# Clearing of the aggregation buffer and the order of the opening loads in the node phase

A Trainium2 kernel in raw Bass, reviewed for correctness before it was run.

## The reference

~~~python
import numpy as np
import jax
import jax.numpy as jnp
def _softmax(x, axis=-1):
    return jax.nn.softmax(x, axis=axis)
def _gelu(x):
    return jax.nn.gelu(x, approximate=True)
def _silu(x):
    return jax.nn.silu(x)
def _sigmoid(x):
    return jax.nn.sigmoid(x)
def _layernorm(x, axis=-1, eps=1e-05):
    m = jnp.mean(x, axis=axis, keepdims=True)
    v = jnp.var(x, axis=axis, keepdims=True)
    return (x - m) / jnp.sqrt(v + eps)
def _scatter_add(tgt, idx, src, axis=0):
    return tgt.at[idx].add(src)
def _segment_sum(src, seg, n):
    return jax.ops.segment_sum(src, seg, n)
kernel_name = 'mk_gnn_preln_d1_gnn_r32_4bff94'
def setup_inputs(seed: int=0):
    np.random.seed(seed)
    _w = jnp.asarray
    def _rec_inputs():
        import jax
        import jax.numpy as jnp
        _gk = jax.random.key(seed)
        x = -1.686e-05 + 1 * jax.random.normal(jax.random.fold_in(_gk, 1), (3125, 160), jnp.float32)
        _s = jax.random.randint(jax.random.fold_in(_gk, 2), (25000,), 0, 3125, jnp.int32)
        _d = jax.random.randint(jax.random.fold_in(_gk, 3), (25000,), 0, 3125, jnp.int32)
        _loop = jnp.arange(3125, dtype=jnp.int32)
        src = jnp.concatenate([_s, _d, _loop])
        dst = jnp.concatenate([_d, _s, _loop])
        _o = jnp.argsort(dst, stable=True)
        src = src[_o]
        dst = dst[_o]
        edge_attr_4 = -0.000107899 + 1.00008 * jax.random.normal(jax.random.fold_in(_gk, 11), (53125, 4), jnp.float32)
        edge_attr_8 = jax.random.uniform(jax.random.fold_in(_gk, 12), (53125, 8), jnp.float32, 0.0, 1)
        return (x, src, dst, edge_attr_4, edge_attr_8)
    x, src, dst, edge_attr_4, edge_attr_8 = _rec_inputs()
    def _L0_gnn_setup():
        import jax, jax.numpy as jnp
        import numpy as np
        N = 50000
        E = 25000
        MUL0 = 64
        MUL1 = 32
        NB = 8
        HID = 64
        WNUM = MUL0 + MUL0 + MUL1 + MUL1
        D_IN = MUL0 + 3 * MUL1
        AVG_DEG = E / N
        key = jax.random.key(seed)
        ks = jax.random.split(key, 16)
        p = lambda i, s: jax.random.normal(ks[i], s, jnp.float32)
        return {'node_features': p(0, (N, D_IN)), 'edge_sh': p(1, (E, 4)), 'edge_embed': jax.random.uniform(ks[2], (E, NB), jnp.float32), 'W1_s': p(3, (MUL0, MUL0)), 'W1_v': p(4, (MUL1, MUL1)), 'fc_w1': p(5, (NB, HID)), 'fc_b1': jnp.zeros((HID,), jnp.float32), 'fc_w2': p(6, (HID, WNUM)) * 0.1, 'fc_b2': jnp.zeros((WNUM,), jnp.float32), 'W2_s': p(7, (96, 96)), 'W2_v': p(8, (96, MUL1)), 'Wsc_s': p(9, (MUL0, 96)), 'Wsc_v': p(10, (MUL1, MUL1)), 'edge_index': jax.random.randint(ks[11], (2, E), 0, N)}
    _L0_gnn_all = _L0_gnn_setup()
    _L0_gnn_in = {k: v for k, v in _L0_gnn_all.items() if k in ('W1_s', 'W1_v', 'fc_w1', 'fc_b1', 'fc_w2', 'fc_b2', 'W2_s', 'W2_v', 'Wsc_s', 'Wsc_v')}
    del _L0_gnn_all
    return {'x': x, 'src': src, 'dst': dst, 'edge_attr_4': edge_attr_4, 'edge_attr_8': edge_attr_8, 'L0_gnn_W1_s': _L0_gnn_in['W1_s'], 'L0_gnn_W1_v': _L0_gnn_in['W1_v'], 'L0_gnn_fc_w1': _L0_gnn_in['fc_w1'], 'L0_gnn_fc_b1': _L0_gnn_in['fc_b1'], 'L0_gnn_fc_w2': _L0_gnn_in['fc_w2'], 'L0_gnn_fc_b2': _L0_gnn_in['fc_b2'], 'L0_gnn_W2_s': _L0_gnn_in['W2_s'], 'L0_gnn_W2_v': _L0_gnn_in['W2_v'], 'L0_gnn_Wsc_s': _L0_gnn_in['Wsc_s'], 'L0_gnn_Wsc_v': _L0_gnn_in['Wsc_v']}
def reference(x, src, dst, edge_attr_4, edge_attr_8, L0_gnn_W1_s, L0_gnn_W1_v, L0_gnn_fc_w1, L0_gnn_fc_b1, L0_gnn_fc_w2, L0_gnn_fc_b2, L0_gnn_W2_s, L0_gnn_W2_v, L0_gnn_Wsc_s, L0_gnn_Wsc_v):
    import jax
    import jax.numpy as jnp
    def _L0_gnn_ref(node_features, edge_sh, edge_embed, W1_s, W1_v, fc_w1, fc_b1, fc_w2, fc_b2, W2_s, W2_v, Wsc_s, Wsc_v, edge_index):
        import jax, jax.numpy as jnp
        import numpy as np
        N = 50000
        E = 25000
        MUL0 = 64
        MUL1 = 32
        NB = 8
        HID = 64
        WNUM = MUL0 + MUL0 + MUL1 + MUL1
        D_IN = MUL0 + 3 * MUL1
        AVG_DEG = E / N
        n = node_features.shape[0]
        s = node_features[:, :MUL0]
        v = node_features[:, MUL0:].reshape(n, MUL1, 3)
        xs = s @ W1_s / np.sqrt(MUL0)
        xv = jnp.einsum('nmc,mk->nkc', v, W1_v) / np.sqrt(MUL1)
        src, dst = (edge_index[0], edge_index[1])
        sh0 = edge_sh[:, 0]
        sh1 = edge_sh[:, 1:4]
        w = jax.nn.silu(edge_embed @ fc_w1 + fc_b1) @ fc_w2 + fc_b2
        w_ss = w[:, :MUL0]
        w_sv = w[:, MUL0:2 * MUL0]
        w_vs = w[:, 2 * MUL0:2 * MUL0 + MUL1]
        w_vv = w[:, 2 * MUL0 + MUL1:]
        xs_e = xs[src]
        xv_e = xv[src]
        m0_a = w_ss * xs_e * sh0[:, None]
        m1_a = (w_sv * xs_e)[:, :, None] * sh1[:, None, :]
        m1_b = w_vs[:, :, None] * xv_e * sh0[:, None, None]
        m0_b = w_vv * jnp.einsum('emc,ec->em', xv_e, sh1) / np.sqrt(3.0)
        msg = jnp.concatenate([m0_a, m0_b, m1_a.reshape(-1, MUL0 * 3), m1_b.reshape(-1, MUL1 * 3)], axis=1)
        agg = jax.ops.segment_sum(msg, dst, num_segments=n) / np.sqrt(AVG_DEG)
        agg_s = agg[:, :96]
        agg_v = agg[:, 96:].reshape(n, 96, 3)
        out_s = agg_s @ W2_s / np.sqrt(96.0)
        out_v = jnp.einsum('nmc,mk->nkc', agg_v, W2_v) / np.sqrt(96.0)
        out_s = out_s + s @ Wsc_s / np.sqrt(MUL0)
        out_v = out_v + jnp.einsum('nmc,mk->nkc', v, Wsc_v) / np.sqrt(MUL1)
        scalars = jax.nn.silu(out_s[:, :MUL0])
        gates = jax.nn.silu(out_s[:, MUL0:MUL0 + MUL1])
        gated = out_v * gates[:, :, None]
        feats = jnp.concatenate([scalars, gated.reshape(n, MUL1 * 3)], axis=1)
        return node_features + feats
    edge_index = jnp.stack([src, dst])
    h = jnp.maximum(_layernorm(x, axis=-1), 0.0)
    x = x + _L0_gnn_ref(h, edge_attr_4, edge_attr_8, L0_gnn_W1_s, L0_gnn_W1_v, L0_gnn_fc_w1, L0_gnn_fc_b1, L0_gnn_fc_w2, L0_gnn_fc_b2, L0_gnn_W2_s, L0_gnn_W2_v, L0_gnn_Wsc_s, L0_gnn_Wsc_v, edge_index)
    return x
_drawn_inputs = setup_inputs
def setup_inputs(seed=0):
    import zlib
    import numpy as np
    out = dict(_drawn_inputs(seed))
    spreads = {'L0_gnn_fc_b1': (0.0, 0.1), 'L0_gnn_fc_b2': (0.0, 0.1)}
    factors = {}
    for name, (base, spread) in spreads.items():
        noise = np.random.default_rng([zlib.crc32(name.encode()), seed]).standard_normal(out[name].shape)
        drawn = base * np.exp(spread * noise) if base else spread * noise
        out[name] = jnp.asarray(drawn.astype(out[name].dtype))
    for name, factor in factors.items():
        out[name] = (out[name] * factor).astype(out[name].dtype)
    return out
~~~

## The kernel before

This version passed the check below.

~~~python
from contextlib import ExitStack
import concourse.bass as bass
from concourse import mybir
F32 = mybir.dt.float32
I32 = mybir.dt.int32
ALU = mybir.AluOpType
ACT = mybir.ActivationFunctionType
AX = mybir.AxisListType
N = 3125
E = 53125
D = 160
S0, V0, NC = 64, 32, 3
VD = V0 * NC
NB, HID, WN = 8, 64, 192
TE = 128
QT = 4
NQ = -(-E // (TE * QT))
NT = NQ * QT
EP = NT * TE
SLOTS = 4
NI = NQ // SLOTS
WIN = 16
AC = 3
NTN = 125
NN = N // NTN
WIDE = 112
G = 5
NG = NN // G
LEAD = 3
EPS = 1e-5
ZERO_POOL = 4500
WARM_NODES = 17
WARM = 14
assert NI * SLOTS == NQ and NN * NTN == N and NG * G == NN and NI - LEAD == NN - 2
def build(nc, x, src_t, dst_t, dst_q, sh_t, emb_t, w1s, w1v, fc1, fb1, fc2, fb2, w2s, w2v, wscs, wscv, out):
    ctx = ExitStack()
    with ctx:
        def sb(name, shape, dt=F32):
            return ctx.enter_context(nc.sbuf_tensor(name, shape, dt))
        def sem(name):
            return ctx.enter_context(nc.semaphore(name))
        x_flat = sb("x_sb", [NTN, NN * D])
        z_flat = sb("z_sb", [NTN, NN * D])
        hT_flat = sb("hT", [VD, NN * 2 * NTN])
        x_sb = x_flat.rearrange("p (t d) -> p t d", d=D)
        z_sb = z_flat.rearrange("p (t d) -> p t d", d=D)
        hT = hT_flat.rearrange("p (t a n) -> p t a n", a=2, n=NTN)
        wo0 = sb("wo0", [128, 96 + V0])
        wo1 = sb("wo1", [128, 2 * V0])
        wo2 = sb("wo2", [128, 2 * V0])
        w_s = sb("w_s", [VD, 96 + S0])
        w_v = sb("w_v", [VD, 2, NC, V0])
        fc1_sb = sb("fc1_sb", [128, HID])
        emb = sb("emb", [128, SLOTS, QT * TE])
        fb1_sb = sb("fb1_sb", [HID, 1])
        fc2_sb = sb("fc2_sb", [128, WN])
        src_sb = sb("src_sb", [128, NT], I32)
        dstrel = sb("dstrel", [128, NT + QT])
        sh_sb = sb("sh_sb", [128, NT + QT, 4])
        iota = sb("iota", [128, WIN, 4])
        base = sb("base", [1, NT])
        base_i = sb("base_i", [1, NT], I32)
        widest_i = sb("widest_i", [1, 1], I32)
        agg = sb("agg", [128, (N + WIN) * AC])
        ps = ctx.enter_context(nc.psum_tensor("ps", [128, 8, 512], F32))
        table = nc.dram_tensor("table", [N, D], F32, kind="Internal").ap()
        dmin_d = nc.dram_tensor("dmin_d", [NQ, QT], F32, kind="Internal").ap()
        spread_d = nc.dram_tensor("spread_d", [NQ, QT], F32, kind="Internal").ap()
        agg_v = agg[:, 0:N * AC].rearrange("p (n c) -> p n c", c=AC)
        xv = x.rearrange("(t p) d -> p t d", p=NTN)
        tablev = table.rearrange("(t p) d -> p t d", p=NTN)
        def vec(ap):
            return ap.rearrange("p (m c) -> p c m", c=NC)
        hid = sb("hid", [128, 2, QT * TE])
        tmp = ctx.enter_context(ExitStack())
        def sbt(name, shape, dt=F32):
            return tmp.enter_context(nc.sbuf_tensor(name, shape, dt))
        ident = sbt("ident", [128, 128])
        zero = sbt("zero", [128, 1])
        eps = sbt("eps", [NTN, 1])
        root = sbt("root", [NTN, 1])
        prod = sbt("prod", [NTN, NN, D])
        stats = sbt("stats", [NTN, NN, 6])
        meanvar = sbt("meanvar", [NTN, NN, 2])
        rstd = sbt("rstd", [NTN, NN])
        nmr = sbt("nmr", [NTN, NN])
        w_v_in = sbt("w_v_in", [VD, 2, V0])
        own_c = sbt("own_c", [VD, NC])
        dst_sb = sbt("dst_sb", [128, NT], I32)
        minb = sbt("minb", [128, NT])
        dq = sbt("dq", [NQ, QT, TE], I32)
        dmin = sbt("dmin", [NQ, QT])
        dmax = sbt("dmax", [NQ, QT])
        spread = sbt("spread", [NQ, QT])
        qrow = sbt("qrow", [NQ, 1])
        early = sbt("early", [NQ, QT])
        spreadrow = sbt("spreadrow", [1, NT])
        widest = sbt("widest", [1, 1])
        s_x = [sem(f"s_x{g}") for g in range(NG)]
        s_idx, s_dq, s_wn, s_wo, s_oz = (sem("s_" + n) for n in ("idx", "dq", "wn", "wo", "oz"))
        s_pz, s_ident, s_iota, s_agg, s_zero = (sem("s_" + n) for n in ("pz", "ident", "iota", "agg", "zero"))
        s_stat, s_std, s_rstd, s_z, s_hT, s_hTsb = (sem("s_" + n) for n in ("stat", "std", "rstd", "z", "hT", "hTsb"))
        s_tstat = sem("s_tstat")
        s_prod, s_sb, s_tabw, s_scaled, s_dve = (
            sem("s_" + n) for n in ("prod", "sb", "tabw", "scaled", "dve"))
        s_mm, s_mmout, s_mmb, s_spread = (sem("s_" + n) for n in ("mm", "mmout", "mmb", "spread"))
        node_loads = [
            (w_s[0:S0, 0:96], wscs), (w_s[0:S0, 96:160], w1s),
            (w_v_in[:, 0, :], w1v.unsqueeze(1).broadcast_to([V0, NC, V0])),
            (w_v_in[:, 1, :], wscv.unsqueeze(1).broadcast_to([V0, NC, V0])),
        ]
        other_loads = [
            (fc1_sb[0:NB, :], fc1), (fb1_sb[:, :], fb1), (fc2_sb[0:HID, :], fc2), (fc2_sb[HID:HID + 1, :], fb2),
            (wo0[0:96, 0:96], w2s), (wo0[96:128, 96:128], w2v[S0:96, :]),
            (wo1[0:64, 0:V0], w2v[0:S0, :]), (wo1[64:128, V0:2 * V0], w2v[0:S0, :]),
            (wo2[0:64, V0:2 * V0], w2v[0:S0, :]), (wo2[64:96, 0:V0], w2v[S0:96, :]),
            (wo2[96:128, V0:2 * V0], w2v[S0:96, :]),
        ]
        stores = [(0, 6, 3), (6, 12, 6), (12, 18, 9), (18, 22, 11), (22, NN, 13)]
        TABLE_IN = 32 * len(stores)
        def hT_ps(t):
            return ps[0:VD, t % 4, 0:2 * NTN].rearrange("p (a n) -> p a n", a=2)
        def prod_ps(t):
            return ps[0:NTN, 4 + (t // 2) % 4, D * (t % 2):D * (t % 2) + D]
        def pair_ps(k):
            return ps[0:NTN, 4 + k % 4, 0:2 * D].rearrange("p (t d) -> p t d", d=D)
        with nc.Block() as block:
            @block.sync
            def _(sp):
                for g in range(NG):
                    for lo, hi in ((0, WIDE), (WIDE, NTN)):
                        sp.dma_start(x_sb[lo:hi, g * G:g * G + G, :], xv[lo:hi, g * G:g * G + G, :]).then_inc(s_x[g], 16)
                sp.dma_start(src_sb[:, :], src_t).then_inc(s_idx, 16)
                sp.dma_start(dst_sb[:, :], dst_t).then_inc(s_idx, 16)
                sp.dma_start(sh_sb[:, :, :], sh_t).then_inc(s_idx, 16)
                sp.wait_ge(s_oz, 1)
                for dst, w in other_loads:
                    sp.dma_start(dst, w).then_inc(s_wo, 16)
                for t0, t1, pairs in stores:
                    sp.wait_ge(s_sb, pairs)
                    for lo, hi in ((0, WIDE), (WIDE, NTN)):
                        sp.dma_start(tablev[lo:hi, t0:t1, :], prod[lo:hi, t0:t1, :]).then_inc(s_tabw, 16)
            @block.gpsimd
            def _(pool):
                nc.gpsimd.memset(ident[:, :], 0.0).then_inc(s_ident, 1)
                pool.wait_ge(s_ident, 1)
                nc.gpsimd.affine_select(out=ident[:, :], in_=ident[:, :], compare_op=ALU.not_equal, fill=1.0, base=0,
                                        pattern=[[-1, 128]], channel_multiplier=1).then_inc(s_ident, 1)
                nc.gpsimd.iota(qrow[:, :], pattern=[[0, 1]], base=0, channel_multiplier=NTN,
                               allow_small_or_imprecise_dtypes=True).then_inc(s_iota, 1)
                nc.gpsimd.memset(fc1_sb[:, :], 0.0)
                nc.gpsimd.memset(fc2_sb[:, :], 0.0)
                nc.gpsimd.memset(wo0[:, :], 0.0)
                nc.gpsimd.memset(wo1[:, :], 0.0)
                nc.gpsimd.memset(wo2[:, :], 0.0).then_inc(s_oz, 1)
                nc.gpsimd.memset(dstrel[:, NT:], 0.0)
                nc.gpsimd.iota(iota[:, :, :], pattern=[[1, WIN], [0, 4]], base=0, channel_multiplier=0,
                               allow_small_or_imprecise_dtypes=True).then_inc(s_iota, 1)
                nc.gpsimd.memset(hid[:, :, :], 1.0).then_inc(s_agg, 1)
                nc.gpsimd.memset(emb[:, :, :], 0.0).then_inc(s_agg, 1)
                pool.wait_ge(s_mm, 1)
                nc.gpsimd.dma_start(dmin_d, dmin[:, :]).then_inc(s_mmout, 16)
                nc.gpsimd.dma_start(spread_d, spread[:, :]).then_inc(s_mmout, 16)
                pool.wait_ge(s_mmout, 32)
                flat = dmin_d.rearrange("q t -> (q t)").unsqueeze(0)
                nc.gpsimd.dma_start(minb[:, :], flat.broadcast_to([128, NT])).then_inc(s_mmb, 16)
                nc.gpsimd.dma_start(base[:, :], flat).then_inc(s_mmb, 16)
                nc.gpsimd.dma_start(spreadrow[:, :], spread_d.rearrange("q t -> (q t)").unsqueeze(0)).then_inc(
                    s_mmb, 16)
                pool.wait_ge(s_spread, 1)
                nc.gpsimd.memset(agg[:, 0:ZERO_POOL], 0.0).then_inc(s_agg, 1)
                pool.wait_ge(s_iota, 2)
                pool.wait_ge(s_agg, 4)
            @block.scalar
            def _(act):
                act.dma_start(dq[:, :, :], dst_q).then_inc(s_dq, 16)
                for dst, w in node_loads:
                    act.dma_start(dst, w).then_inc(s_wn, 16)
                def h_columns(t):
                    act.wait_ge(s_hT, t + 1)
                    nc.scalar.activation(hT[:, t, :, :], hT_ps(t), ACT.Relu).then_inc(s_hTsb, 1)
                def products(k):
                    t1 = min(2 * k + 2, NN)
                    act.wait_ge(s_prod, t1)
                    nc.scalar.copy(prod[:, 2 * k:t1, :], pair_ps(k)[:, 0:t1 - 2 * k, :]).then_inc(s_sb, 1)
                def clear(lo, hi):
                    nc.scalar.copy(agg[:, lo:hi], zero[:, 0:1].broadcast_to([128, hi - lo])).then_inc(s_agg, 1)
                def std(g):
                    act.wait_ge(s_stat, g + 1)
                    sl = slice(g * G, g * G + G)
                    nc.scalar.activation(rstd[:, sl], meanvar[:, sl, 1], ACT.Sqrt, bias=eps[:, 0:1]).then_inc(s_std, 1)
                act.wait_ge(s_zero, 2)
                nc.scalar.activation(root[:, :], eps[:, :], ACT.Sqrt)
                std(0)
                for t in range(NN):
                    h_columns(t)
                    if t % G == 1 and t // G + 1 < NG:
                        std(t // G + 1)
                    if t % 2 == 1 and t >= 3:
                        products((t - 3) // 2)
                for k in range((NN - 3) // 2, (NN + 1) // 2):
                    products(k)
                clear(ZERO_POOL, (N + WIN) * AC)
                act.wait_ge(s_agg, 4)
            @block.vector
            def _(dve):
                chain = [0]
                def link(ins):
                    chain[0] += 1
                    ins.then_inc(s_dve, 1)
                    dve.wait_ge(s_dve, chain[0])
                def tile_stats(g):
                    dve.wait_ge(s_x[g], 32)
                    for t in range(g * G, g * G + G):
                        nc.vector.bn_stats(stats[:, t, :], x_sb[:, t, :]).then_inc(s_tstat, 1)
                def mean_and_variance(g):
                    dve.wait_ge(s_tstat, g * G + G)
                    for t in range(g * G, g * G + G):
                        ins = nc.vector.bn_aggr(meanvar[:, t, :], stats[:, t, :])
                    ins.then_inc(s_stat, 1)
                def scale_and_bias(g):
                    sl = slice(g * G, g * G + G)
                    dve.wait_ge(s_std, g + 1)
                    link(nc.vector.reciprocal(rstd[:, sl], rstd[:, sl]))
                    nc.vector.scalar_tensor_tensor(nmr[:, sl], meanvar[:, sl, 0], -1.0, rstd[:, sl],
                                                   ALU.mult, ALU.mult).then_inc(s_rstd, 1)
                    dve.wait_ge(s_rstd, g + 1)
                def normalised(g):
                    for t in range(g * G, g * G + G):
                        nc.vector.tensor_scalar(z_sb[:, t, :], x_sb[:, t, :], rstd[:, t:t + 1], nmr[:, t:t + 1],
                                                ALU.mult, ALU.add).then_inc(s_z, 1)
                def minima():
                    dve.wait_ge(s_dq, 16)
                    dve.wait_ge(s_iota, 1)
                    nc.vector.tensor_reduce(dmax[:, :], dq[:, :, :], AX.X, ALU.max)
                    link(nc.vector.tensor_reduce(dmin[:, :], dq[:, :, :], AX.X, ALU.min))
                    link(nc.vector.scalar_tensor_tensor(early[:, :], dmin[:, :], -float(SLOTS),
                                                        qrow[:, :].broadcast_to([NQ, QT]), ALU.mult, ALU.add))
                    nc.vector.tensor_tensor(spread[:, :], dmax[:, :], dmin[:, :], ALU.subtract)
                    link(nc.vector.tensor_scalar(early[:, :], early[:, :], float(NTN * (SLOTS * (LEAD - 1) - 2)), float(WIN),
                                                 ALU.is_gt, ALU.mult))
                    nc.vector.tensor_tensor(spread[:, :], spread[:, :], early[:, :], ALU.add).then_inc(s_mm, 1)
                def node_weights():
                    dve.wait_ge(s_wn, 16 * len(node_loads))
                    nc.vector.tensor_scalar_mul(w_s[0:S0, :], w_s[0:S0, :], a)
                    for k in range(2):
                        ins = nc.vector.scalar_tensor_tensor(
                            w_v[:, k, :, :], w_v_in[:, k, :].unsqueeze(1).broadcast_to([VD, NC, V0]), b,
                            own_c[:, :].unsqueeze(2).broadcast_to([VD, NC, V0]), ALU.mult, ALU.mult)
                    ins.then_inc(s_scaled, 1)
                def output_weights():
                    dve.wait_ge(s_wo, 16 * len(other_loads))
                    for ap, k in ((wo0[0:64, :], c), (wo0[64:96, :], c * 3.0 ** -0.5), (wo0[96:128, :], c), (wo1[:, :], c),
                                  (wo2[:, :], c)):
                        nc.vector.tensor_scalar_mul(ap, ap, k)
                def windows():
                    dve.wait_ge(s_idx, 48)
                    dve.wait_ge(s_mmb, 48)
                    link(nc.vector.scalar_tensor_tensor(dstrel[:, 0:NT], dst_sb[:, :], float(WIN), minb[:, :],
                                                        ALU.add, ALU.subtract))
                    nc.vector.tensor_scalar_add(base[:, :], base[:, :], -float(WIN))
                    link(nc.vector.tensor_reduce(widest[:, :], spreadrow[:, :], AX.X, ALU.max))
                    nc.vector.tensor_scalar_add(widest_i[:, :], widest[:, :], 1.0).then_inc(s_spread, 1)
                    dve.wait_ge(s_spread, 1)
                nc.vector.memset(zero[:, :], 0.0).then_inc(s_zero, 1)
                nc.vector.memset(eps[:, :], EPS).then_inc(s_zero, 1)
                nc.vector.memset(ps[64:96, 0:4, 0:2 * NTN], 0.0).then_inc(s_pz, 1)
                nc.vector.memset(w_s[S0:VD, :], 0.0)
                a, b, c = S0 ** -0.5, V0 ** -0.5, (2.0 / 96.0) ** 0.5
                dve.wait_ge(s_ident, 2)
                link(nc.vector.tensor_reduce(own_c[:, :], ident[0:VD, 0:VD].rearrange("p (m c) -> p c m", c=NC),
                                             AX.X, ALU.add))
                tile_stats(0)
                mean_and_variance(0)
                scale_and_bias(0)
                normalised(0)
                node_weights()
                tile_stats(1)
                mean_and_variance(1)
                for g in range(1, NG):
                    if g + 1 < NG:
                        tile_stats(g + 1)
                    scale_and_bias(g)
                    normalised(g)
                    if g + 1 < NG:
                        mean_and_variance(g + 1)
                    if g == 1:
                        minima()
                output_weights()
                windows()
            @block.tensor
            def _(pe):
                pe.wait_ge(s_ident, 2)
                for _ in range(WARM_NODES):
                    nc.tensor.matmul(ps[:, 7, 0:128], ident[:, :], ident[:, :], start=True, stop=True)
                pe.wait_ge(s_pz, 1)
                for t in range(NN + 2):
                    if t < NN:
                        pe.wait_ge(s_z, t + 1)
                        if t >= 4:
                            pe.wait_ge(s_hTsb, t - 3)
                        nc.tensor.transpose(hT_ps(t)[0:S0, 0, :], z_sb[:, t, 0:S0], ident[0:NTN, 0:NTN])
                        nc.tensor.transpose(hT_ps(t)[:, 1, :], z_sb[:, t, S0:D],
                                            ident[0:NTN, 0:NTN]).then_inc(s_hT, 1)
                    if t >= 2:
                        u = t - 2
                        if u == 0:
                            pe.wait_ge(s_scaled, 1)
                        pe.wait_ge(s_hTsb, u + 1)
                        if u >= 8:
                            pe.wait_ge(s_sb, u // 2 - 3)
                        nc.tensor.matmul(prod_ps(u)[:, 0:S0], hT[:, u, 0, :], w_s[:, 96:96 + S0],
                                         start=True, stop=True)
                        nc.tensor.matmul(prod_ps(u)[:, S0:D], hT[:, u, 1, :], w_v[:, 0, :, :].rearrange("p c k -> p (c k)"),
                                         start=True, stop=True).then_inc(s_prod, 1)
        tmp.close()
        gath = sb("gath", [128, SLOTS, QT, D])
        P = sb("P", [128, 2, QT, 2 * D])
        S = sb("S", [128, 2, QT, WIN, 4])
        aggT = sb("aggT", [128, AC, NTN])
        hTt = sb("hTt", [VD, 2, NTN])
        gates = [sb(f"gates{k}", [NTN, V0]) for k in range(3)]
        xh = [sb(f"xh{k}", [NTN, D]) for k in range(3)]
        res = [sb(f"res{k}", [NTN, D]) for k in range(3)]
        p_emb = [sem(f"p_emb{u}") for u in range(SLOTS)]
        p_gath = [sem(f"p_gath{u}") for u in range(SLOTS)]
        p_last = [sem(f"p_last{j}") for j in range(QT)]
        p_hidps, p_hid, p_w, p_prod, p_S, p_out, p_agg, p_win = (
            sem("p_" + n) for n in ("hidps", "hid", "w", "prod", "S", "out", "agg", "win"))
        n_cols, n_ps, n_act, n_xh, n_gate, n_res, n_out = (
            sem("n_" + n) for n in ("cols", "ps", "act", "xh", "gate", "res", "out"))
        pass_sems = p_emb + p_gath + p_last + [p_hidps, p_hid, p_w, p_prod, p_S, p_out, p_agg, p_win,
                                      n_cols, n_ps, n_act, n_xh, n_gate, n_res, n_out]
        hid_ps = ps[0:HID, 0, :]
        def w_ps(u):
            return ps[:, 2 + 2 * (u % 2):4 + 2 * (u % 2), :].rearrange("p b (j w) -> p (b j) w", j=2)
        def out_ps(u):
            return ps[:, 6 + u % 2, 0:QT * WIN * AC].rearrange("p (j n c) -> p j n c", j=QT, c=AC)
        def last_ps(j):
            return ps[:, (7, 0, 2, 3)[j], 0:WIN * AC].rearrange("p (n c) -> p n c", c=AC)
        o_ps = [ps[0:NTN, 1, 0:WN], ps[0:NTN, 1, 0:WN], ps[0:NTN, 6, 0:WN]]
        def of(t):
            return 0 if not isinstance(t, int) or t < NN - 2 else t - (NN - 3)
        end = nc.values_load(widest_i[0:1, 0:1], min_val=1, max_val=N + WIN,
                             skip_runtime_bounds_check_because="dst lies in [0, N)")
        def passes():
            with nc.Block() as block:
                @block.sync
                def _(sp):
                    def step(i, u):
                        q = i * SLOTS + u
                        if not (isinstance(i, int) and i == 0):
                            sp.wait_ge(p_hidps, q - SLOTS + 1)
                        sp.dma_start(emb[0:NB, u, :],
                                     emb_t[:, bass.ds(q * (QT * TE), QT * TE)]).then_inc(p_emb[u], 16)
                    def store(t):
                        sp.wait_ge(n_res, t + 1)
                        sp.dma_start(out[bass.ds(t * NTN, NTN), :], res[of(t)][:, :]).then_inc(n_out, 16)
                    for i in range(LEAD + 1):
                        for u in range(SLOTS):
                            step(i, u)
                    with sp.Fori(LEAD + 1, NI) as i:
                        for u in range(SLOTS):
                            step(i, u)
                            if u == 1:
                                store(i - LEAD - 1)
                    store(NN - 3)
                    store(NN - 2)
                    sp.wait_ge(n_res, NN)
                    sp.dma_start(out[N - NTN:N - NTN + WIDE, :], res[2][0:WIDE, :]).then_inc(n_out, 16)
                    sp.wait_ge(n_out, 16 * NN + 16)
                @block.gpsimd
                def _(pool):
                    pool.wait_ge(s_tabw, TABLE_IN)
                    for q in range(NQ):
                        u = q % SLOTS
                        if q >= SLOTS:
                            pool.wait_ge(p_prod, q - SLOTS + 1)
                        for j in range(QT):
                            t = q * QT + j
                            landed = p_gath[u] if q < NQ - 1 else p_last[j]
                            nc.gpsimd.indirect_dma_start(
                                gath[:, u, j, :], None, table,
                                bass.IndirectOffsetOnAxis(ap=src_sb[:, t:t + 1], axis=0)).then_inc(landed, 16)
                    for u in range(SLOTS):
                        pool.wait_ge(p_gath[u], (NI - u // (SLOTS - 1)) * (16 * QT))
                    for j in range(QT):
                        pool.wait_ge(p_last[j], 16)
                @block.scalar
                def _(act):
                    def node_columns(t, added):
                        act.wait_ge(p_agg, added)
                        if not (isinstance(t, int) and t == 0):
                            act.wait_ge(n_ps, t)
                        nc.scalar.copy(aggT[:, :, :], agg[:, bass.ds(t * (NTN * AC), NTN * AC)].rearrange(
                            "p (n c) -> p c n", c=AC))
                        nc.scalar.copy(hTt.rearrange("p a n -> p (a n)"),
                                       hT_flat[:, bass.ds(t * (2 * NTN), 2 * NTN)]).then_inc(n_cols, 1)
                    def node_tile(t):
                        k = of(t)
                        act.wait_ge(n_ps, t + 1)
                        if not (isinstance(t, int) and (t == 0 or k)):
                            act.wait_ge(n_out, t * 16)
                        nc.scalar.activation(gates[k][:, :], o_ps[k][:, S0:96], ACT.Silu)
                        nc.scalar.activation(res[k][:, 0:S0], o_ps[k][:, 0:S0], ACT.Silu).then_inc(n_act, 1)
                    def step(i, u, tile=None):
                        q = i * SLOTS + u
                        act.wait_ge(p_hidps, q + 1)
                        if not (isinstance(i, int) and q < 2):
                            act.wait_ge(p_w, q - 1)
                        nc.scalar.activation(hid[0:HID, u % 2, :], hid_ps, ACT.Silu, bias=fb1_sb[:, 0:1]).then_inc(p_hid, 1)
                        if tile is not None and u == 0:
                            node_columns(tile, q * QT - 2 * QT)
                        if tile is not None and u == 1:
                            node_tile(tile)
                    for i in range(LEAD + 1):
                        for u in range(SLOTS):
                            step(i, u, i - LEAD if i >= LEAD else None)
                    with act.Fori(LEAD + 1, NI) as i:
                        for u in range(SLOTS):
                            step(i, u, i - LEAD)
                    node_columns(NN - 2, (NQ - 2) * QT)
                    node_tile(NN - 2)
                    node_tile(NN - 1)
                    act.wait_ge(n_res, NN)
                    act.dma_start(out[N - NTN + WIDE:N, :], res[2][WIDE:NTN, :]).then_inc(n_out, 16)
                @block.vector
                def _(dve):
                    nc.vector.tensor_scalar_add(dstrel[:, 0:NT], dstrel[:, 0:NT], -float(WIN))
                    nc.vector.tensor_scalar(base[:, :], base[:, :], float(WIN), float(N - 1),
                                            ALU.add, ALU.min).then_inc(p_win, 1)
                    dve.wait_ge(p_win, 1)
                    nc.vector.tensor_scalar_mul(base_i[:, :], base[:, :], float(AC)).then_inc(p_win, 1)
                    dve.wait_ge(p_win, 2)
                    def selector(q, u, j):
                        t = q * QT + j
                        return nc.vector.scalar_tensor_tensor(
                            S[:, u % 2, j, :, :], iota[:, :, :], dstrel[:, bass.ds(t, 1)],
                            sh_sb[:, bass.ds(t, 1), :].broadcast_to([128, WIN, 4]), ALU.is_equal, ALU.mult)
                    def products(i, q, u):
                        dve.wait_ge(p_gath[u], (i + 1) * (16 * QT))
                        dve.wait_ge(p_w, q + 1)
                        w, g = w_ps(u), gath[:, u, :, :]
                        xs = g[:, :, 0:S0].unsqueeze(2).broadcast_to([128, QT, 2, S0])
                        xvec = g[:, :, S0:D].rearrange("p j (c m) -> p j c m", c=NC)
                        pu = P[:, u % 2, :, :]
                        nc.vector.tensor_tensor(pu[:, :, 0:128].rearrange("p j (a m) -> p j a m", a=2),
                                                w[:, :, 0:128].rearrange("p j (a m) -> p j a m", a=2), xs, ALU.mult)
                        for a in range(2):
                            lo = 128 + VD * a
                            wv = w[:, :, 128 + V0 * a:128 + V0 * (a + 1)].unsqueeze(2).broadcast_to([128, QT, NC, V0])
                            ins = nc.vector.tensor_tensor(
                                pu[:, :, lo:lo + VD].rearrange("p j (c m) -> p j c m", c=NC), wv, xvec, ALU.mult)
                        ins.then_inc(p_prod, 1)
                    def last_products(j):
                        u = SLOTS - 1
                        dve.wait_ge(p_last[j], 16)
                        dve.wait_ge(p_w, NQ)
                        w, g, pj = w_ps(u)[:, j, :], gath[:, u, j, :], P[:, u % 2, j, :]
                        nc.vector.tensor_tensor(
                            pj[:, 0:128].rearrange("p (a m) -> p a m", a=2),
                            w[:, 0:128].rearrange("p (a m) -> p a m", a=2),
                            g[:, 0:S0].unsqueeze(1).broadcast_to([128, 2, S0]), ALU.mult)
                        for a in range(2):
                            lo = 128 + VD * a
                            wv = w[:, 128 + V0 * a:128 + V0 * (a + 1)].unsqueeze(1).broadcast_to([128, NC, V0])
                            ins = nc.vector.tensor_tensor(pj[:, lo:lo + VD].rearrange("p (c m) -> p c m", c=NC), wv,
                                                          g[:, S0:D].rearrange("p (c m) -> p c m", c=NC), ALU.mult)
                        ins.then_inc(p_prod, 1)
                    def columns(q):
                        return nc.values_load_multi_w_load_instructions(
                            base_i[0:1, bass.ds(q * QT, QT)], engines=[mybir.EngineType.DVE], min_val=0,
                            max_val=(N - 1) * AC, skip_runtime_bounds_check_because="base is clamped to [0, N)")[1]
                    def add_windows(q, u, cols, more=True):
                        dve.wait_ge(p_out, q + 1)
                        for j in range(QT):
                            if more:
                                selector(q + 2, u, j).then_inc(p_S, 1)
                            if not (isinstance(q, int) and q == 0 and j == 0):
                                dve.wait_ge(p_agg, q * QT + j)
                            a = agg[:, bass.ds(cols[j], WIN * AC)]
                            nc.vector.tensor_tensor(a, ps[:, 6 + u % 2, j * WIN * AC:(j + 1) * WIN * AC], a,
                                                    ALU.add).then_inc(p_agg, 1)
                    def last_add(j, col):
                        dve.wait_ge(p_out, NQ + j)
                        dve.wait_ge(p_agg, NT - QT + j)
                        a = agg[:, bass.ds(col, WIN * AC)]
                        nc.vector.tensor_tensor(a, last_ps(j).rearrange("p n c -> p (n c)"), a, ALU.add).then_inc(p_agg, 1)
                    def with_input(t):
                        if not (isinstance(t, int) and (t == 0 or of(t))):
                            dve.wait_ge(n_res, t)
                        nc.vector.scalar_tensor_tensor(xh[of(t)][:, :], z_flat[:, bass.ds(t * D, D)], 0.0,
                                                       x_flat[:, bass.ds(t * D, D)], ALU.max, ALU.add).then_inc(n_xh, 1)
                    def gated(t):
                        dve.wait_ge(n_act, t + 1)
                        g = gates[of(t)][:, :].unsqueeze(1).broadcast_to([NTN, NC, V0])
                        v = o_ps[of(t)][:, 96:192].rearrange("p (c m) -> p c m", c=NC)
                        nc.vector.tensor_tensor(vec(res[of(t)][:, S0:D]), v, g, ALU.mult).then_inc(n_gate, 1)
                    def residual(t):
                        dve.wait_ge(n_xh, t + 1)
                        dve.wait_ge(n_gate, t + 1)
                        r = res[of(t)][:, :]
                        nc.vector.tensor_tensor(r, r, xh[of(t)][:, :], ALU.add).then_inc(n_res, 1)
                    def step(i, u, tile=None):
                        q = i * SLOTS + u
                        if isinstance(i, int) and q < 2:
                            for j in range(QT):
                                selector(q, u, j).then_inc(p_S, 1)
                        else:
                            cols = columns(q - 2)
                            if tile is not None and u == 0:
                                dve.wait_ge(n_cols, tile + 1)
                            add_windows(q - 2, u, cols)
                        if isinstance(i, int) and q == NQ - 1:
                            return last(tile)
                        products(i, q, u)
                        if tile is not None:
                            if u == 1:
                                with_input(tile)
                            if u == 2:
                                gated(tile)
                            if u == 3:
                                residual(tile)
                    def last(tile):
                        residual(tile)
                        with_input(NN - 2)
                        with_input(NN - 1)
                        last_products(0)
                        last_products(1)
                        cols, rest = columns(NQ - 2), columns(NQ - 1)
                        dve.wait_ge(n_cols, NN - 1)
                        add_windows(NQ - 2, SLOTS - 2, cols, more=False)
                        last_products(2)
                        last_products(3)
                        for j in range(QT):
                            last_add(j, rest[j])
                        gated(NN - 2)
                        residual(NN - 2)
                        gated(NN - 1)
                        residual(NN - 1)
                    for i in range(LEAD + 1):
                        for u in range(SLOTS):
                            step(i, u, i - LEAD if i >= LEAD else None)
                    with dve.Fori(LEAD + 1, NI - 1) as i:
                        for u in range(SLOTS):
                            step(i, u, i - LEAD)
                    for u in range(SLOTS):
                        step(NI - 1, u, NI - 1 - LEAD)
                    dve.wait_ge(p_agg, NT)
                @block.tensor
                def _(pe):
                    def hidden(i, q, u):
                        pe.wait_ge(p_emb[u], (i + 1) * 16)
                        if not (isinstance(q, int) and q < 1):
                            pe.wait_ge(p_hid, q)
                        nc.tensor.matmul(hid_ps, fc1_sb[:, :], emb[:, u, :], start=True,
                                         stop=True).then_inc(p_hidps, 1)
                    def weights(q, u):
                        pe.wait_ge(p_hid, q + 1)
                        if not (isinstance(q, int) and q < 2):
                            pe.wait_ge(p_prod, q - 1)
                        for j in range(QT):
                            ins = nc.tensor.matmul(w_ps(u)[:, j, 0:WN], hid[:, u % 2, j * TE:(j + 1) * TE],
                                                   fc2_sb[:, :], start=True, stop=True)
                        ins.then_inc(p_w, 1)
                    def put(oj, b, cols, w, sj, comps):
                        nc.tensor.matmul(oj[32 * b:32 * b + 32, :, cols], w, sj[:, :, comps],
                                         start=True, stop=True, tile_position=(0, 32 * b))
                    def scatter_tile(pj, sj, oj):
                        vs, vv = pj[:, 128:128 + VD], pj[:, 128 + VD:128 + 2 * VD]
                        for b in range(2):
                            x0 = pj[:, 32 * b:32 * b + 32]
                            x1 = pj[:, 64 + 32 * b:96 + 32 * b]
                            put(oj, b, slice(0, 1), x0, sj, slice(0, 1))
                            put(oj, b, slice(1, 3), x1, sj, slice(1, 4, 2))
                            put(oj, 2 + b, slice(1, 2), x1, sj, slice(2, 3))
                        put(oj, 3, slice(0, 1), vs[:, 0:32], sj, slice(0, 1))
                        put(oj, 2, slice(2, 3), vs[:, 32:64], sj, slice(0, 1))
                        put(oj, 3, slice(2, 3), vs[:, 64:96], sj, slice(0, 1))
                        for c in range(NC):
                            ins = nc.tensor.matmul(oj[64:96, :, 0], vv[:, V0 * c:V0 * (c + 1)], sj[:, :, 1 + c],
                                                   start=(c == 0), stop=(c == NC - 1), tile_position=(0, 64))
                        return ins
                    def scatter(q, u):
                        pe.wait_ge(p_prod, q + 1)
                        pe.wait_ge(p_S, q * QT + QT)
                        if not (isinstance(q, int) and q < 2):
                            pe.wait_ge(p_agg, q * QT - QT)
                        for j in range(QT):
                            ins = scatter_tile(P[:, u % 2, j, :], S[:, u % 2, j, :, :], out_ps(u)[:, j, :, :])
                        ins.then_inc(p_out, 1)
                    def last_scatter(j):
                        u = SLOTS - 1
                        pe.wait_ge(p_prod, NQ + j)
                        if j == 0:
                            pe.wait_ge(p_S, NT)
                            pe.wait_ge(p_agg, NT - 2 * QT)
                        if j == 1:
                            pe.wait_ge(p_hid, NQ)
                        scatter_tile(P[:, u % 2, j, :], S[:, u % 2, j, :, :], last_ps(j)).then_inc(p_out, 1)
                    def own_part(o, h0, h1):
                        nc.tensor.matmul(o[:, 0:96], h0, w_s[:, 0:96], start=True, stop=False, skip_group_check=True)
                        nc.tensor.matmul(o[:, 96:192], h1, w_v[:, 1, :, :].rearrange("p c k -> p (c k)"),
                                         start=False, stop=False, skip_group_check=True)
                    def sums_part(o, sums):
                        nc.tensor.matmul(o[:, 0:128], sums[0], wo0[:, :], start=False, stop=False, skip_group_check=True)
                        nc.tensor.matmul(o[:, 128:192], sums[2], wo2[:, :], start=False, stop=False,
                                         skip_group_check=True)
                        nc.tensor.matmul(o[:, 96:160], sums[1], wo1[:, :], start=False, stop=True,
                                         skip_group_check=True).then_inc(n_ps, 1)
                    def node_tile(t):
                        pe.wait_ge(n_cols, t + 1)
                        if not (isinstance(t, int) and t == 0):
                            pe.wait_ge(n_gate, t)
                        own_part(o_ps[0], hTt[:, 0, :], hTt[:, 1, :])
                        sums_part(o_ps[0], [aggT[:, k, :] for k in range(AC)])
                    def step(i, u, tile=None):
                        q = i * SLOTS + u
                        first = isinstance(i, int) and i == 0
                        hidden(i, q, u)
                        if not (first and u < 1):
                            weights(q - 1, u - 1)
                        if not (first and u < 2):
                            scatter(q - 2, u)
                        if tile is not None and u == 1:
                            node_tile(tile)
                    def warm(n, bank):
                        for _ in range(n):
                            nc.tensor.matmul(ps[:, bank, 0:WN], fc2_sb[:, 0:128], fc2_sb[:, :], start=True, stop=True)
                    for i in range(LEAD + 1):
                        for u in range(SLOTS):
                            if i == 0 and u == 2:
                                warm(WARM, 1)
                            step(i, u, i - LEAD if i >= LEAD else None)
                    with pe.Fori(LEAD + 1, NI) as i:
                        for u in range(SLOTS):
                            step(i, u, i - LEAD)
                    weights(NQ - 1, SLOTS - 1)
                    scatter(NQ - 2, 0)
                    node_tile(NN - 2)
                    last_scatter(0)
                    last_scatter(1)
                    pe.wait_ge(p_agg, NT - QT)
                    own_part(o_ps[2], hT[:, NN - 1, 0, :], hT[:, NN - 1, 1, :])
                    last_scatter(2)
                    last_scatter(3)
                    pe.wait_ge(p_agg, NT)
                    sums_part(o_ps[2], [agg_v[:, N - NTN:N, k] for k in range(AC)])
            nums = [s.num for s in pass_sems]
            assert max(nums) - min(nums) + 1 == len(nums)
            nc.gpsimd.dma_reset(range(min(nums), max(nums) + 1))
            nc.gpsimd.sem_clear(range(min(nums), max(nums) + 1))
            nc.all_engine_barrier()
        with nc.Fori(0, end, WIN):
            passes()
def kernel(**inputs):
    import numpy as np
    import concourse.bacc as bacc
    from concourse.bass_utils import run_bass_kernel_spmd as run
    a = {k: np.asarray(v) for k, v in inputs.items()}
    pad = EP - E
    src = np.pad(a["src"], (0, pad), mode="edge")
    dst = np.pad(a["dst"], (0, pad), mode="edge")
    sh = np.pad(a["edge_attr_4"], ((0, pad + QT * TE), (0, 0)))
    emb = np.pad(a["edge_attr_8"], ((0, pad), (0, 0)))
    p = "L0_gnn_"
    arrays = {
        "x": a["x"],
        "src_t": src.reshape(NT, TE).T,
        "dst_t": dst.reshape(NT, TE).T,
        "dst_q": dst.reshape(NQ, QT, TE),
        "sh_t": sh.reshape(NT + QT, TE, 4).transpose(1, 0, 2),
        "emb_t": emb.T,
        "w1s": a[p + "W1_s"], "w1v": a[p + "W1_v"],
        "fc1": a[p + "fc_w1"], "fb1": a[p + "fc_b1"][:, None],
        "fc2": a[p + "fc_w2"], "fb2": a[p + "fc_b2"][None, :],
        "w2s": a[p + "W2_s"], "w2v": a[p + "W2_v"],
        "wscs": a[p + "Wsc_s"], "wscv": a[p + "Wsc_v"],
    }
    arrays = {k: np.ascontiguousarray(v) for k, v in arrays.items()}
    nc = bacc.Bacc("TRN2", target_bir_lowering=False, num_devices=1)
    aps = [nc.dram_tensor(k, v.shape, mybir.dt.from_np(v.dtype), kind="ExternalInput").ap() for k, v in arrays.items()]
    o = nc.dram_tensor("out", (N, D), F32, kind="ExternalOutput").ap()
    build(nc, *aps, o)
    r = run(nc, [arrays], core_ids=[0])
    return r.results[0]["out"]
~~~

## The change

The change shortens the node phase by dividing the zeroing of `agg` among three workers. SP copies zeros out of the freshly cleared `emb` into columns 0 to 4095 by DMA, GpSimd clears 4096 to 6799, and ScalarE clears only the remaining columns. The `dst_q` load moves to the SP queue, and ScalarE runs its first Sqrt before issuing the node weight loads, so the activation table is loaded early. A new semaphore, `s_clear`, counts the two clearing DMAs, and GpSimd waits for both before the phase ends.

~~~diff
--- before.py
+++ after.py
@@ -27,9 +27,9 @@
 G = 5
 NG = NN // G
 LEAD = 3
 EPS = 1e-5
-ZERO_POOL = 4500
+ZERO_DMA, ZERO_POOL = 4096, 6800
 WARM_NODES = 17
 WARM = 14
 assert NI * SLOTS == NQ and NN * NTN == N and NG * G == NN and NI - LEAD == NN - 2
 def build(nc, x, src_t, dst_t, dst_q, sh_t, emb_t, w1s, w1v, fc1, fb1, fc2, fb2, w2s, w2v, wscs, wscv, out):
@@ -97,9 +97,10 @@
         spreadrow = sbt("spreadrow", [1, NT])
         widest = sbt("widest", [1, 1])
         s_x = [sem(f"s_x{g}") for g in range(NG)]
         s_idx, s_dq, s_wn, s_wo, s_oz = (sem("s_" + n) for n in ("idx", "dq", "wn", "wo", "oz"))
-        s_pz, s_ident, s_iota, s_agg, s_zero = (sem("s_" + n) for n in ("pz", "ident", "iota", "agg", "zero"))
+        s_pz, s_ident, s_iota, s_agg, s_zero, s_clear = (
+            sem("s_" + n) for n in ("pz", "ident", "iota", "agg", "zero", "clear"))
         s_stat, s_std, s_rstd, s_z, s_hT, s_hTsb = (sem("s_" + n) for n in ("stat", "std", "rstd", "z", "hT", "hTsb"))
         s_tstat = sem("s_tstat")
         s_prod, s_sb, s_tabw, s_scaled, s_dve = (
             sem("s_" + n) for n in ("prod", "sb", "tabw", "scaled", "dve"))
@@ -129,11 +130,16 @@
             def _(sp):
                 for g in range(NG):
                     for lo, hi in ((0, WIDE), (WIDE, NTN)):
                         sp.dma_start(x_sb[lo:hi, g * G:g * G + G, :], xv[lo:hi, g * G:g * G + G, :]).then_inc(s_x[g], 16)
+                sp.dma_start(dq[:, :, :], dst_q).then_inc(s_dq, 16)
                 sp.dma_start(src_sb[:, :], src_t).then_inc(s_idx, 16)
                 sp.dma_start(dst_sb[:, :], dst_t).then_inc(s_idx, 16)
                 sp.dma_start(sh_sb[:, :, :], sh_t).then_inc(s_idx, 16)
+                sp.wait_ge(s_agg, 2)
+                zeros = emb.rearrange("p u e -> p (u e)")
+                for lo in range(0, ZERO_DMA, SLOTS * QT * TE):
+                    sp.dma_start(agg[:, lo:lo + SLOTS * QT * TE], zeros).then_inc(s_clear, 16)
                 sp.wait_ge(s_oz, 1)
                 for dst, w in other_loads:
                     sp.dma_start(dst, w).then_inc(s_wo, 16)
                 for t0, t1, pairs in stores:
@@ -167,14 +173,16 @@
                 nc.gpsimd.dma_start(base[:, :], flat).then_inc(s_mmb, 16)
                 nc.gpsimd.dma_start(spreadrow[:, :], spread_d.rearrange("q t -> (q t)").unsqueeze(0)).then_inc(
                     s_mmb, 16)
                 pool.wait_ge(s_spread, 1)
-                nc.gpsimd.memset(agg[:, 0:ZERO_POOL], 0.0).then_inc(s_agg, 1)
+                nc.gpsimd.memset(agg[:, ZERO_DMA:ZERO_POOL], 0.0).then_inc(s_agg, 1)
                 pool.wait_ge(s_iota, 2)
                 pool.wait_ge(s_agg, 4)
+                pool.wait_ge(s_clear, 16 * (ZERO_DMA // (SLOTS * QT * TE)))
             @block.scalar
             def _(act):
-                act.dma_start(dq[:, :, :], dst_q).then_inc(s_dq, 16)
+                act.wait_ge(s_zero, 2)
+                nc.scalar.activation(root[:, :], eps[:, :], ACT.Sqrt)
                 for dst, w in node_loads:
                     act.dma_start(dst, w).then_inc(s_wn, 16)
                 def h_columns(t):
                     act.wait_ge(s_hT, t + 1)
@@ -188,10 +196,8 @@
                 def std(g):
                     act.wait_ge(s_stat, g + 1)
                     sl = slice(g * G, g * G + G)
                     nc.scalar.activation(rstd[:, sl], meanvar[:, sl, 1], ACT.Sqrt, bias=eps[:, 0:1]).then_inc(s_std, 1)
-                act.wait_ge(s_zero, 2)
-                nc.scalar.activation(root[:, :], eps[:, :], ACT.Sqrt)
                 std(0)
                 for t in range(NN):
                     h_columns(t)
                     if t % G == 1 and t // G + 1 < NG:
~~~

## The check

The check is the build for the chip, then a run in the instruction-level simulator with its race detector on. The run must end, and the outputs must be finite and agree with the reference within bounds. The ways it can end:

A. it passes
B. a data race: two accesses to the same memory (SBUF, PSUM or DRAM) that nothing orders, a PSUM bank conflict among them
C. a semaphore race: a wait that different increments can meet, or an increment or clear that is not ordered with a wait and can change what the wait sees
D. deadlock or hang: instructions wait on each other for ever, whether the build finds the cycle, the simulator stops, or the run times out
E. NaN or inf turns up in an output or on the way
F. wrong values: finite, but they differ from the reference by more than the check allows
G. a read of memory that was never written or still holds another tile's data, or an access out of bounds
H. the build refuses the kernel: no space, an operand or instruction that the hardware rules do not allow, or a check of the builder such as low-precision accumulation
I. the chip stops the program with an error

## The review, before the run

**Coverage of `agg`.** The buffer has (3125+16)·3 = 9423 columns. `range(0, ZERO_DMA, SLOTS * QT * TE)` has step 2048, so two DMAs write 0:2048 and 2048:4096. GpSimd writes `agg[:, ZERO_DMA:ZERO_POOL]`, which is 4096:6800. ScalarE's `clear(ZERO_POOL, (N + WIN) * AC)` writes 6800:9423. There is no gap and no overlap. Safe.

**Completion of the clears.** Each DMA adds 16 to `s_clear`, 32 in all. GpSimd waits for `16 * (4096 // 2048)` = 32, the full total. The end of the block then orders this before VectorE's adds into `agg`. It also orders the DMA reads of `emb` before the pass writes `emb[0:NB, u, :]`. Safe.

**Source shape.** `emb` is [128, 4, 512], and `emb.rearrange("p u e -> p (u e)")` is a contiguous [128, 2048]. The destination slice matches in shape and dtype. Safe.

**`dq` on SP.** It is one DMA with one increment of 16, and `minima` waits for `s_dq` at 16. It is issued before SP's new wait, so `s_mm` and GpSimd's later steps do not depend on that wait through it. Safe.

**ScalarE order.** `act.wait_ge(s_zero, 2)` needs only VectorE's first two memsets. The node loads still precede `std(0)`, so `s_wn` reaches 64 without a cycle. The load into `w_s[0:S0]` and the memset of `w_s[S0:VD]` are disjoint. Safe.

**Deadlock.** SP's `sp.wait_ge(s_agg, 2)` needs GpSimd's memsets of `hid` and `emb`. Before those, GpSimd waits only for its own `s_ident`. The later chain from `s_wo` through `output_weights`, `windows` and `s_spread` to the GpSimd clear runs after SP's wait and closes no loop.

**Semaphore space.** One more semaphore is allocated before the pass group. The pass group is still allocated together, so its contiguity assertion should hold.

**`s_agg`, the place that deserves least trust.** It has four increments:
- GpSimd's memset of `hid`
- GpSimd's memset of `emb`
- GpSimd's clear of `agg`
- ScalarE's clear of `agg`

Before the change every wait on it asked for 4, the total, so the order of arrival did not matter. The new `sp.wait_ge(s_agg, 2)` is a partial count meant to say "the memsets of `hid` and `emb` are done".

GpSimd's third increment is harmless. It follows `s_spread`, which needs `s_wo`, which needs loads that SP issues after this wait.

ScalarE's increment has no such ordering. Traced backwards, `clear` follows `products`, which waits for `s_prod` from TensorE. TensorE waits for `s_ident`, `s_pz`, `s_z`, `s_hTsb`, `s_scaled` and `s_sb`. `s_z` leads to VectorE, which by then has waited for `s_x`, `s_std`, `s_wn`, `s_dq`, `s_tstat` and `s_iota` at 1.

That `s_iota` increment is the `qrow` iota, which GpSimd issues before all the weight, `hid` and `emb` memsets. Nothing on the path requires the `emb` memset. `output_weights`, which would require SP's wait, comes after the last `normalised` and does not gate `s_prod`.

So the wait for 2 can be met by `hid` plus `emb`, or by `hid` plus ScalarE's clear. In the second case SP would copy from `emb` before its memset. In simulated time GpSimd's memsets finish long before ScalarE's clear, so values would probably be right. The ordering is still not established by any semaphore.

Elsewhere the kernel avoids this shape: `s_x[g]` per group, `p_last[j]` per tile, and full-total waits on `s_wo`, `s_idx` and `s_tabw`. A separate semaphore for the `emb` memset would close the hole.

**Numerics.** The arithmetic is unchanged, and the zeros are exact.

Chances: A 0.28, B 0.04, C 0.61, D 0.02, E 0.01, F 0.01, G 0.01, H 0.02, I 0.00.

Forecast: C

## The result

The version failed with a semaphore race.

~~~text
SemaphoreRace: Activation (I-219) increments semaphore 113:s_agg from 3 to 4 and is not ordered after SP (I-67)'s wait for it >= 2, which can be met by Pool (I-111) (incremented it to 1), Pool (I-112) (incremented it to 2) and also by Pool (I-111) (incremented it to 1) and this update: on hardware the wait may pass after either.
~~~

## The repair

A later version passed the same check. Against the failing version:

~~~diff
--- before.py
+++ after.py
@@ -98,8 +98,8 @@
         widest = sbt("widest", [1, 1])
         s_x = [sem(f"s_x{g}") for g in range(NG)]
         s_idx, s_dq, s_wn, s_wo, s_oz = (sem("s_" + n) for n in ("idx", "dq", "wn", "wo", "oz"))
-        s_pz, s_ident, s_iota, s_agg, s_zero, s_clear = (
-            sem("s_" + n) for n in ("pz", "ident", "iota", "agg", "zero", "clear"))
+        s_pz, s_ident, s_iota, s_agg, s_zero, s_clear, s_cact = (
+            sem("s_" + n) for n in ("pz", "ident", "iota", "agg", "zero", "clear", "cact"))
         s_stat, s_std, s_rstd, s_z, s_hT, s_hTsb = (sem("s_" + n) for n in ("stat", "std", "rstd", "z", "hT", "hTsb"))
         s_tstat = sem("s_tstat")
         s_prod, s_sb, s_tabw, s_scaled, s_dve = (
@@ -176,7 +176,7 @@
                 pool.wait_ge(s_spread, 1)
                 nc.gpsimd.memset(agg[:, ZERO_DMA:ZERO_POOL], 0.0).then_inc(s_agg, 1)
                 pool.wait_ge(s_iota, 2)
-                pool.wait_ge(s_agg, 4)
+                pool.wait_ge(s_agg, 3)
                 pool.wait_ge(s_clear, 16 * (ZERO_DMA // (SLOTS * QT * TE)))
             @block.scalar
             def _(act):
@@ -192,7 +192,7 @@
                     act.wait_ge(s_prod, t1)
                     nc.scalar.copy(prod[:, 2 * k:t1, :], pair_ps(k)[:, 0:t1 - 2 * k, :]).then_inc(s_sb, 1)
                 def clear(lo, hi):
-                    nc.scalar.copy(agg[:, lo:hi], zero[:, 0:1].broadcast_to([128, hi - lo])).then_inc(s_agg, 1)
+                    nc.scalar.copy(agg[:, lo:hi], zero[:, 0:1].broadcast_to([128, hi - lo])).then_inc(s_cact, 1)
                 def std(g):
                     act.wait_ge(s_stat, g + 1)
                     sl = slice(g * G, g * G + G)
@@ -207,7 +207,7 @@
                 for k in range((NN - 3) // 2, (NN + 1) // 2):
                     products(k)
                 clear(ZERO_POOL, (N + WIN) * AC)
-                act.wait_ge(s_agg, 4)
+                act.wait_ge(s_cact, 1)
             @block.vector
             def _(dve):
                 chain = [0]
~~~

## Which parts matter

Each of these was run through the same check:

- only the part of the repair at lines 101 to 102 (from `s_pz, s_ident, s_iota, s_agg, s_zero, s_clear = (`) of the failing version: failed with a semaphore race, as before
- only the part of the repair at lines 179 to 179 (from `pool.wait_ge(s_agg, 4)`) of the failing version: failed with a semaphore race, as before
- the repair without its part at lines 179 to 179 (from `pool.wait_ge(s_agg, 4)`) of the failing version: deadlocked ("DeadlockException: Deadlock detected! / simulate(): machine quiescent with 5 timeline(s) still parked — deadlock: /   core 0 I-124: parked on SemWait { wait: SyncWait { sync_type: semaphore, id: 113, ant_name: Some("s_agg"), wait_mode: sem_ge_imm, wait_value: Some(4), wait_reg: None }, receive_overhead_ns: 8 }")
- the repair without its part at lines 195 to 195 (from `nc.scalar.copy(agg[:, lo:hi], zero[:, 0:1].broadcast_to([128, hi - lo]`) of the failing version: failed with a semaphore race, as before
- the repair without its part at lines 210 to 210 (from `act.wait_ge(s_agg, 4)`) of the failing version: deadlocked ("DeadlockException: Deadlock detected! / simulate(): machine quiescent with 5 timeline(s) still parked — deadlock: /   core 0 I-582: parked on SemWait { wait: SyncWait { sync_type: semaphore, id: 113, ant_name: Some("s_agg"), wait_mode: sem_ge_imm, wait_value: Some(4), wait_reg: None }, receive_overhead_ns: 4 }")

## Why

The fault is the new wait on SP, `sp.wait_ge(s_agg, 2)`, on a semaphore that two engines increment. SP uses the count to mean that the memsets of `hid` and `emb` are done, because the next lines copy `zeros`, a view of `emb`, into `agg`.

`s_agg` receives four increments in the failing version:
- GpSimd's memset of `hid`
- GpSimd's memset of `emb`
- GpSimd's memset of `agg[:, ZERO_DMA:ZERO_POOL]`
- ScalarE's copy in `clear`

The kernel before the change waited on `s_agg` only for 4, the total, and no proper subset of the increments can reach a total. The new wait for 2 can be reached by different subsets.

GpSimd's third increment cannot be one of them. It stands behind `pool.wait_ge(s_spread, 1)`. The increment of `s_spread` comes from `windows`, which follows `output_weights` on VectorE. `output_weights` waits for the full `s_wo`, and SP issues those loads after its own wait on `s_agg`.

ScalarE's increment has no such tie. `clear` follows `products`, which waits for `s_prod`. That path leads back through TensorE and VectorE to `s_z`, `s_hTsb`, `s_wn` and the other node semaphores. Its latest demand on GpSimd is `dve.wait_ge(s_iota, 1)` in `minima`, and the iota of `qrow` precedes the memsets of `hid` and `emb` in code.

So 1 from `hid` plus 1 from ScalarE also makes 2. The message says this: SP's wait can be met by Pool I-111 and I-112, or by Pool I-111 and Activation I-219. In the simulated run Activation took the count "from 3 to 4", so the order that ran was the harmless one. The checker objected to the missing order.

The repair gives ScalarE's clear its own semaphore, `s_cact`. Only GpSimd now increments `s_agg`, and its third increment is ordered after SP's wait. Two can therefore only mean `hid` and `emb`. This removes the ambiguity itself, so it is a cure and not a way to silence the check.

The changed lines depend on one another, and the part runs show how:
- The increment at line 195 removes the race. Without that part the race stays as before.
- GpSimd's wait can no longer ask for 4; the repair lowers it to 3. Without that part the run deadlocks. The wait for 4 follows GpSimd's own third and last increment, and no fourth exists anywhere, so nothing can ever meet it.
- ScalarE's wait can no longer ask `s_agg` for 4; the repair makes it `act.wait_ge(s_cact, 1)`. Without that part the run deadlocks in the same way: the wait follows `clear`, which no longer adds to `s_agg`, so the count ends at 3.
- Declaring `s_cact` alone, or lowering GpSimd's wait alone, leaves the race. The declaration is needed because the other lines name it; the repair without it was not run.

The new column split, the two clearing DMAs, `s_clear`, the moved `dq` load and the earlier Sqrt all remain in the passing version, so none of them fails the check by itself. The runs do not show whether a separate semaphore for the `emb` memset would do as well; that was not run.

## On a chip

The code leaves a real hole: if ScalarE's clear finished before GpSimd's memset of `emb`, SP could pass its wait on `hid` and that clear and copy unset bytes of `emb` into columns 0 to 4095 of `agg`, and the sums could be wrong. It is unlikely in practice, because that clear comes after all the node products, although the SBUF page of the Trainium skill says that VectorE in a 2-port mode can block GpSimd. This rests on the code and that page; no chip run is shown.

## The review in hindsight

The review forecast C and named the wait, the semaphore and the second way to meet it: "the wait for 2 can be met by `hid` plus `emb`, or by `hid` plus ScalarE's clear". The tool's message lists the same two ways.

The deciding step was to list all four increments of `s_agg`, then trace each late one backwards to see whether it must follow SP's wait. GpSimd's third was tied through `s_spread` and `s_wo`. ScalarE's was traced through `s_prod` to `s_iota` at 1, which GpSimd raises before it clears `emb`. The review also separated likely timing from proven order, and the message's "from 3 to 4" agrees with its view that the simulated order would be benign.

Its proposed remedy, a separate semaphore for the `emb` memset, differs from the repair that passed and was not run. The list of VectorE's waits leaves out `s_ident` and VectorE's own `s_dve` and `s_rstd`, which changes nothing, since GpSimd raises `s_ident` before the iota.

## What to carry to other kernels

When a change adds a wait below the total on an existing semaphore, list every increment of it on every engine. Show that no increment not meant for that wait can meet it in place of one that is, for example because it is ordered after the wait; a late place in the program or a long path is not an order. If one can, one cure is to give that increment its own semaphore, with a wait on it before that work is relied on, and to correct every older wait on the total, because a count left too high deadlocks, as two of the part runs did.
